# A change to a kernel

A Trainium2 kernel in Tile. Each change is traced through the code before it is run; then its result is given, and at the end why.

## The inputs

From the reference program:

~~~python
kernel_name = 'mk_macaron_d2_jaxref_r8_f4e529'
~~~

The reference program's inputs, by name, type and shape:

~~~text
L0_attn_x: float32 [8, 256, 128]
L0_attn_W_dq: float32 [128, 32]
L0_attn_W_uq: float32 [32, 128]
L0_attn_W_dkv: float32 [128, 32]
L0_attn_W_uk: float32 [32, 128]
L0_attn_W_uv: float32 [32, 128]
L0_attn_W_o: float32 [128, 128]
L0_ffn_norm_weight: float32 [128]
L0_ffn_router_weight: float32 [8, 128]
L0_ffn_gate_up_weight: float32 [8, 704, 128]
L0_ffn_down_weight: float32 [8, 128, 352]
L0_ffn_residual_alpha: float32 []
L1_attn_gate_W: float32 [1152, 128]
L1_attn_value_W: float32 [128, 128]
L1_attn_gamma: float32 [128]
L1_attn_beta: float32 [128]
L1_ffn_W_r: float32 [128, 128]
L1_ffn_W_k: float32 [128, 128]
L1_ffn_W_v: float32 [128, 128]
L1_ffn_mu_r: float32 [128]
L1_ffn_mu_k: float32 [128]
~~~

## The kernel

This version passes the check below.

~~~python
from contextlib import ExitStack
import concourse.bass as bass
import concourse.tile as tile
from concourse import mybir
from concourse.masks import make_identity
from concourse._compat import with_exitstack
F32 = mybir.dt.float32
BF16 = mybir.dt.bfloat16
AF = mybir.ActivationFunctionType
ALU = mybir.AluOpType
AX = mybir.AxisListType
PSUM = bass.MemoryType.PSUM
P = 128
NG = 4
GT = 4
S = 256
E = 8
HID = 352
CH = ((0, 128), (128, 128), (256, 96))
NH = 16
DK = 8
DC = 32
SHIFTS = (0, -32, -16, -4, -1, 1, 4, 16, 32)
PAD = 32
NEG = -1e30
LN_EPS = 1e-5
RMS_EPS = 1e-6
@with_exitstack
def tile_macaron(ctx: ExitStack, tc: tile.TileContext, a: dict, out: bass.AP):
    nc = tc.nc
    const = ctx.enter_context(tc.tile_pool(name="const", bufs=1))
    wk = ctx.enter_context(tc.tile_pool(name="wk", bufs=2))
    ps_tp = ctx.enter_context(tc.tile_pool(name="ps_tp", bufs=2, space=PSUM))
    def ctile(name, shape, dtype=F32):
        return const.tile(shape, dtype, tag=name, name=name)
    x = [ctile(f"x{g}", [P, GT, P]) for g in range(NG)]
    xv = a["x"].rearrange("(g t p) d -> g p t d", p=P, t=GT)
    nc.sync.dma_start(out=x[0], in_=xv[0])
    norm_w = ctile("norm_w", [P, 1])
    nc.scalar.dma_start(out=norm_w, in_=a["norm_w"])
    router = ctile("router", [P, E])
    nc.scalar.dma_start(out=router, in_=a["routerT"])
    ha = ctile("ha", [P, 1])
    nc.scalar.dma_start(out=ha, in_=a["alpha"].partition_broadcast(P))
    gu = [ctile(f"gu{e}", [P, 2 * HID]) for e in range(E)]
    dw = [ctile(f"dw{e}", [P, len(CH), P]) for e in range(E)]
    for e in range(E):
        nc.sync.dma_start(out=gu[e], in_=a["guT"][e])
        nc.scalar.dma_start(
            out=dw[e][:, 0:2, :], in_=a["dwT"][e, 0:256, :].rearrange("(c p) d -> p c d", p=P)
        )
        nc.scalar.dma_start(out=dw[e][0:96, 2, :], in_=a["dwT"][e, 256:352, :])
        if e < NG - 1:
            nc.sync.dma_start(out=x[e + 1], in_=xv[e + 1])
    wd = ctile("wd", [P, 2 * DC])
    nc.sync.dma_start(out=wd[:, 0:DC], in_=a["W_dq"])
    nc.sync.dma_start(out=wd[:, DC : 2 * DC], in_=a["W_dkv"])
    wu = ctile("wu", [2 * DC, P])
    nc.sync.dma_start(out=wu[0:DC, :], in_=a["W_uq"])
    nc.sync.dma_start(out=wu[DC : 2 * DC, :], in_=a["W_uk"])
    wuv = ctile("wuv", [2 * DC, P])
    nc.sync.dma_start(out=wuv[DC : 2 * DC, :], in_=a["W_uv"])
    wo = ctile("wo", [P, P])
    nc.sync.dma_start(out=wo, in_=a["W_o"])
    wr = ctile("wr", [P, P])
    nc.sync.dma_start(out=wr, in_=a["WrT"])
    wkk = ctile("wkk", [P, P])
    nc.sync.dma_start(out=wkk, in_=a["WkT"])
    wv = ctile("wv", [P, P])
    nc.sync.dma_start(out=wv, in_=a["WvT"])
    mu_r = ctile("mu_r", [P, 1])
    nc.sync.dma_start(out=mu_r, in_=a["mu_r"])
    mu_k = ctile("mu_k", [P, 1])
    nc.sync.dma_start(out=mu_k, in_=a["mu_k"])
    vw = ctile("vw", [P, P])
    nc.sync.dma_start(out=vw, in_=a["valueT"])
    gw = ctile("gw", [P, len(SHIFTS) * P])
    nc.sync.dma_start(out=gw, in_=a["gateT"])
    gamma = ctile("gamma", [P, P])
    nc.sync.dma_start(out=gamma, in_=a["gamma"].partition_broadcast(P))
    beta = ctile("beta", [P, P])
    nc.sync.dma_start(out=beta, in_=a["beta"].partition_broadcast(P))
    ident = ctile("ident", [P, P])
    make_identity(nc, ident)
    ident_b = ctile("ident_b", [P, P], BF16)
    nc.vector.tensor_copy(ident_b, ident)
    lower = ctile("lower", [P, E, E])
    nc.gpsimd.memset(lower, 1.0)
    nc.gpsimd.affine_select(
        out=lower, in_=lower, compare_op=ALU.is_gt, fill=0.0, base=0,
        pattern=[[1, E], [-1, E]], channel_multiplier=0,
    )
    mask_q = ctile("mask_q", [P, 4, P], BF16)
    nc.gpsimd.memset(mask_q, 0.0)
    nc.gpsimd.affine_select(
        out=mask_q, in_=mask_q, compare_op=ALU.is_ge, fill=NEG, base=0,
        pattern=[[0, 4], [-1, P]], channel_multiplier=1,
    )
    mask_k = ctile("mask_k", [P, 4, P], BF16)
    nc.gpsimd.memset(mask_k, 0.0)
    nc.gpsimd.affine_select(
        out=mask_k, in_=mask_k, compare_op=ALU.is_ge, fill=NEG, base=0,
        pattern=[[0, 4], [1, P]], channel_multiplier=-1,
    )
    onerow = ctile("onerow", [P, 1])
    nc.vector.tensor_reduce(
        out=onerow, in_=ident.rearrange("p (j r) -> p j r", r=32)[:, :, DK], axis=AX.X, op=ALU.add
    )
    nc.vector.tensor_scalar(ha, ha, -0.5, 2.0, ALU.max, ALU.min)
    nc.vector.tensor_scalar(ha, ha, 0.5, None, ALU.mult)
    wup = ctile("wup", [2 * DC, NH, 32])
    nc.gpsimd.memset(wup, 0.0)
    nc.vector.tensor_copy(wup[:, :, 0:DK], wu.rearrange("p (h d) -> p h d", d=DK))
    mpad = [[ctile(f"mpad{b}{q}", [P, 4, 4, 32]) for q in range(2)] for b in range(2)]
    for row in mpad:
        for m in row:
            nc.gpsimd.memset(m, 0.0)
    def stats(src, moe=False):
        st = wk.tile([P, GT, 6], F32, tag="st", name="st", bufs=3)
        mv = wk.tile([P, GT, 2], F32, tag="mv", name="mv", bufs=3)
        for t in range(GT):
            nc.vector.bn_stats(st[:, t, :], src[:, t, :])
        for t in range(GT):
            nc.vector.bn_aggr(mv[:, t, :], st[:, t, :])
        n = 2 if moe else 1
        vv = wk.tile([P, n, GT], F32, tag=f"vv{n}", name="vv", bufs=3)
        nc.vector.tensor_scalar(vv[:, 0, :], mv[:, :, 1], LN_EPS, None, ALU.add)
        if moe:
            nc.vector.tensor_scalar(
                vv[:, 1, :], mv[:, :, 1], 1.0 + RMS_EPS, LN_EPS * RMS_EPS, ALU.mult, ALU.add
            )
        sd = wk.tile([P, n, GT], F32, tag=f"sd{n}", name="sd", bufs=3)
        nc.scalar.activation(sd, vv, AF.Sqrt)
        rs = wk.tile([P, n, GT], F32, tag=f"rs{n}", name="rs", bufs=3)
        nc.vector.reciprocal(rs, sd)
        return mv, rs
    def normalise(dst, src, mv, rs, k=0):
        for t in range(GT):
            nc.vector.tensor_scalar(
                dst[:, t, :], src[:, t, :], mv[:, t, 0:1], rs[:, k, t : t + 1],
                ALU.subtract, ALU.mult,
            )
    def transposed(src, n=GT):
        pt = ps_tp.tile([P, GT, P], F32, tag="tp", name="pt")
        for t in range(n):
            nc.tensor.transpose(pt[:, t, :], src[:, t, :], ident)
        return pt
    def layer_norm_T(g):
        mv, rs = stats(x[g])
        y = wk.tile([P, GT, P], F32, tag="y", name="y")
        normalise(y, x[g], mv, rs)
        return transposed(y)
    def moe_prep(g):
        mv, rs = stats(x[g], moe=True)
        n = wk.tile([P, GT, P], F32, tag="n", name="n")
        normalise(n, x[g], mv, rs, 1)
        pt = transposed(n)
        nT = wk.tile([P, GT * P], F32, tag="nT", name="nT")
        nc.scalar.activation(nT, pt.rearrange("p t d -> p (t d)"), AF.Copy, scale=norm_w)
        y = wk.tile([P, GT, P], F32, tag="y", name="y")
        normalise(y, x[g], mv, rs, 0)
        nc.vector.scalar_tensor_tensor(x[g], y, 0.5, x[g], ALU.mult, ALU.add)
        pl = ps_tp.tile([P, GT, E], F32, tag="tp", name="pl")
        for t in range(GT):
            nc.tensor.matmul(
                pl[:, t, :], lhsT=nT[:, bass.ts(t, P)], rhs=router, start=True, stop=True
            )
        mx = wk.tile([P, GT, 1], F32, tag="mx", name="mx")
        nc.vector.tensor_reduce(out=mx, in_=pl, axis=AX.X, op=ALU.max)
        lg = wk.tile([P, GT, E], F32, tag="lg", name="lg")
        nc.vector.tensor_tensor(lg, pl, mx.to_broadcast([P, GT, E]), ALU.subtract)
        ex = wk.tile([P, GT, E], F32, tag="ex", name="ex")
        nc.scalar.activation(ex, lg, AF.Exp)
        shape = [P, GT, E, E]
        other = ex.unsqueeze(2).to_broadcast(shape)
        own = ex.unsqueeze(3).to_broadcast(shape)
        gt = wk.tile(shape, F32, tag="gt", name="gt")
        nc.vector.tensor_tensor(gt, other, own, ALU.is_gt)
        eq = wk.tile(shape, F32, tag="eq", name="eq")
        nc.vector.tensor_tensor(eq, other, own, ALU.is_equal)
        nc.vector.tensor_tensor(eq, eq, lower.unsqueeze(1).to_broadcast(shape), ALU.mult)
        nc.vector.tensor_tensor(gt, gt, eq, ALU.add)
        rank = wk.tile([P, GT, E], F32, tag="rank", name="rank")
        nc.vector.tensor_reduce(out=rank, in_=gt, axis=AX.X, op=ALU.add)
        top = wk.tile([P, GT, E], F32, tag="top", name="top")
        nc.vector.scalar_tensor_tensor(top, rank, 2.0, ex, ALU.is_lt, ALU.mult)
        sm = wk.tile([P, GT, 1], F32, tag="sm", name="sm")
        nc.vector.tensor_reduce(out=sm, in_=top, axis=AX.X, op=ALU.add)
        ri = wk.tile([P, GT, 1], F32, tag="ri", name="ri")
        nc.vector.reciprocal(ri, sm)
        nc.vector.tensor_scalar(ri, ri, ha, None, ALU.mult)
        comb = wk.tile([P, GT, E], F32, tag="comb", name="comb")
        nc.vector.tensor_tensor(comb, top, ri.to_broadcast([P, GT, E]), ALU.mult)
        return nT, comb
    def moe_body(g, prepared, ps):
        nT, comb = prepared
        def down(e, h):
            po = ps.tile([P, GT, P], F32, tag="dn", name="po", bufs=2)
            for t in range(GT):
                for c, (_, k) in enumerate(CH):
                    nc.tensor.matmul(
                        po[:, t, :], lhsT=h[:k, c, bass.ts(t, P)], rhs=dw[e][:k, c, :],
                        start=(c == 0), stop=(c == len(CH) - 1),
                    )
            for t in range(GT):
                nc.vector.scalar_tensor_tensor(
                    x[g][:, t, :], po[:, t, :], comb[:, t, e : e + 1], x[g][:, t, :],
                    ALU.mult, ALU.add,
                )
        before = None
        for e in range(E):
            h = wk.tile([P, len(CH), GT * P], F32, tag="w8", name="h")
            for c, (c0, k) in enumerate(CH):
                pg = ps.tile([P, GT * P], F32, tag="mm", name="pg", bufs=4)
                nc.tensor.matmul(
                    pg[:k, :], lhsT=gu[e][:, c0 : c0 + k], rhs=nT, start=True, stop=True
                )
                pu = ps.tile([P, GT * P], F32, tag="mm", name="pu", bufs=4)
                nc.tensor.matmul(
                    pu[:k, :], lhsT=gu[e][:, HID + c0 : HID + c0 + k], rhs=nT,
                    start=True, stop=True,
                )
                sg = wk.tile([P, GT * P], F32, tag="w1", name="sg", bufs=3)
                nc.scalar.activation(sg[:k, :], pg[:k, :], AF.Silu)
                nc.vector.tensor_tensor(h[:k, c, :], sg[:k, :], pu[:k, :], ALU.mult)
            if before is not None:
                down(*before)
            before = (e, h)
        down(*before)
    def attn_prep(g):
        pt = layer_norm_T(g)
        yT = wk.tile([P, GT * P], F32, tag="nT", name="yT")
        nc.scalar.copy(yT, pt.rearrange("p t d -> p (t d)"))
        return yT
    def attn_body(g, yT, ps):
        def proj():
            return ps_tp.tile([P, GT * P], F32, tag="tp", name="pj")
        pc = proj()
        nc.tensor.matmul(pc[: 2 * DC, :], lhsT=wd, rhs=yT, start=True, stop=True)
        cT = wk.tile([2 * DC, GT * P], F32, tag="cT", name="cT")
        nc.scalar.copy(cT, pc[: 2 * DC, :])
        qT = wk.tile([P, 4, GT * P], F32, tag="qT", name="qT")
        kT = wk.tile([P, 4, GT * P], F32, tag="kT", name="kT")
        for hg in range(4):
            pq = proj()
            nc.tensor.matmul(
                pq, lhsT=wup[0:DC, 4 * hg : 4 * hg + 4, :].rearrange("p j r -> p (j r)"),
                rhs=cT[0:DC, :], start=True, stop=True,
            )
            nc.scalar.copy(qT[:, hg, :], pq)
            pk = proj()
            nc.tensor.matmul(
                pk, lhsT=wup[DC : 2 * DC, 4 * hg : 4 * hg + 4, :].rearrange("p j r -> p (j r)"),
                rhs=cT[DC : 2 * DC, :], start=True, stop=True,
            )
            nc.vector.tensor_scalar(kT[:, hg, :], pk, onerow, None, ALU.add)
        va = wk.tile([P, GT, NH, 32], F32, tag="va", name="va")
        nc.gpsimd.memset(va[:, :, :, DK:32], 1.0)
        pv = proj()
        for t in range(GT):
            nc.tensor.matmul(
                pv[:, bass.ts(t, P)], lhsT=cT[DC : 2 * DC, bass.ts(t, P)],
                rhs=wuv[DC : 2 * DC, :], start=True, stop=True,
            )
        nc.vector.tensor_copy(
            va[:, :, :, 0:DK], pv.rearrange("p (t h d) -> p t h d", h=NH, d=DK)
        )
        def scores(jp, rows, rt, cols, ct, mask):
            sc = ps.tile([P, 2, 4, P], F32, tag="sc", name="sc", bufs=2)
            if mask is not None:
                for jj in range(2):
                    nc.tensor.matmul(sc[:, jj], lhsT=ident_b, rhs=mask, start=True, stop=False)
            for hg in range(4):
                for jj in range(2):
                    r = slice(32 * (2 * jp + jj), 32 * (2 * jp + jj) + 32)
                    nc.tensor.matmul(
                        sc[:, jj, hg, :],
                        lhsT=rows[r, hg, bass.ts(rt, P)], rhs=cols[r, hg, bass.ts(ct, P)],
                        start=(mask is None), stop=(mask is None or hg == 3),
                    )
            return sc
        def greatest(b):
            t0, t1 = 2 * b, 2 * b + 1
            m0, m1 = mpad[b]
            tmp = wk.tile([P, 2, 4, 4], F32, tag="mtmp", name="mtmp")
            for jp in range(2):
                js = slice(2 * jp, 2 * jp + 2)
                def take(dst, sc):
                    nc.vector.tensor_reduce(out=dst, in_=sc, axis=AX.X, op=ALU.max, negate=True)
                take(m0[:, :, js, DK].rearrange("p h j -> p j h"), scores(jp, qT, t0, kT, t0, mask_q))
                take(tmp[:, 0, js, :], scores(jp, qT, t1, kT, t0, None))
                take(tmp[:, 1, js, :], scores(jp, qT, t1, kT, t1, mask_q))
            nc.vector.tensor_tensor(
                m1[:, :, :, DK].rearrange("p h j -> p j h"), tmp[:, 0], tmp[:, 1], ALU.min
            )
            for h2 in range(2):
                pm = ps_tp.tile([P, 2, 2, P], F32, tag="tp", name="pm")
                for i in range(2):
                    for q in range(2):
                        nc.tensor.transpose(
                            pm[:, i, q, :],
                            mpad[b][q][:, 2 * h2 + i].rearrange("p j r -> p (j r)"), ident,
                        )
                dst = qT[:, 2 * h2 : 2 * h2 + 2, b * S : (b + 1) * S]
                nc.vector.tensor_tensor(
                    dst, dst, pm.rearrange("p i q n -> p i (q n)"), ALU.add
                )
        def attend(b):
            t0, t1 = 2 * b, 2 * b + 1
            po = ps.tile([P, 4, S], F32, tag="po", name="po", bufs=1)
            def probs(dst, jp, kt, qt, mask):
                sc = scores(jp, kT, kt, qT, qt, mask)
                nc.scalar.activation(dst, sc, AF.Exp, scale=DK ** -0.5)
            def values(jp, ep0, ep1):
                for hg in range(4):
                    for t, ep, q in ((t0, ep0, slice(0, S)), (t1, ep1, slice(P, S))):
                        for jj in range(2):
                            j = 2 * jp + jj
                            nc.tensor.matmul(
                                po[32 * j : 32 * j + 32, hg, q],
                                lhsT=va[:, t, 4 * hg + j, :], rhs=ep[:, jj, hg, :],
                                start=(t == t0), stop=(t == t1),
                            )
            waiting = None
            for jp in range(2):
                ep0 = wk.tile([P, 2, 4, S], F32, tag="w8", name="ep0")
                ep1 = wk.tile([P, 2, 4, P], F32, tag="ep1", name="ep1")
                probs(ep0[:, :, :, 0:P], jp, t0, t0, mask_k)
                probs(ep0[:, :, :, P:S], jp, t0, t1, None)
                if waiting is not None:
                    values(*waiting)
                probs(ep1, jp, t1, t1, mask_k)
                waiting = (jp, ep0, ep1)
            values(*waiting)
            av = wk.tile([P, 4, S], F32, tag="av", name="av")
            nc.scalar.copy(av[:, 0:2, :], po[:, 0:2, :])
            nc.vector.tensor_copy(av[:, 2:4, :], po[:, 2:4, :])
            return av
        def project(b, av):
            o = wk.tile([P, 2, P], F32, tag="o", name="o")
            for q in range(2):
                pa = transposed(av[:, :, bass.ts(q, P)]).rearrange("p h (j r) -> p h j r", r=32)
                ri = wk.tile([P, 4, 4, 1], F32, tag="rden", name="rden")
                nc.vector.reciprocal(ri, pa[:, :, :, DK : DK + 1])
                nc.vector.tensor_tensor(
                    o[:, q, :].rearrange("p (h j d) -> p h j d", h=4, d=DK), pa[:, :, :, 0:DK],
                    ri.to_broadcast([P, 4, 4, DK]), ALU.mult,
                )
            pt = transposed(o, 2)
            oT = wk.tile([P, 2, P], F32, tag="oT", name="oT")
            nc.scalar.copy(oT, pt[:, 0:2, :])
            pr = ps_tp.tile([P, 2, P], F32, tag="tp", name="pr")
            for q in range(2):
                nc.tensor.matmul(pr[:, q, :], lhsT=oT[:, q, :], rhs=wo, start=True, stop=True)
            dst = x[g][:, 2 * b : 2 * b + 2, :]
            nc.vector.tensor_tensor(dst, dst, pr, ALU.add)
        greatest(0)
        greatest(1)
        av0 = attend(0)
        av1 = attend(1)
        project(0, av0)
        project(1, av1)
    def mix_prep(g):
        pt = layer_norm_T(g)
        yT = wk.tile([P, 2, S + 1], F32, tag="w6", name="yTs")
        nc.gpsimd.memset(yT[:, :, 0:1], 0.0)
        nc.scalar.copy(yT[:, :, 1 : S + 1], pt.rearrange("p (b t) d -> p b (t d)", b=2))
        now, prev = yT[:, :, 1 : S + 1], yT[:, :, 0:S]
        df = wk.tile([P, 2, S], F32, tag="w5", name="df")
        nc.gpsimd.tensor_tensor(df, now, prev, ALU.subtract)
        xk = wk.tile([P, 2, S], F32, tag="xk", name="xk")
        nc.vector.scalar_tensor_tensor(xk, df, mu_k, prev, ALU.mult, ALU.add)
        xr = wk.tile([P, 2, S], F32, tag="xr", name="xr")
        nc.vector.scalar_tensor_tensor(xr, df, mu_r, prev, ALU.mult, ALU.add)
        return xk, xr
    def mix_body(g, prepared, ps):
        xk, xr = (t.rearrange("p b s -> p (b s)") for t in prepared)
        pk = ps.tile([P, GT * P], F32, tag="mm", name="pk", bufs=4)
        nc.tensor.matmul(pk, lhsT=wkk, rhs=xk, start=True, stop=True)
        pr = ps.tile([P, GT, P], F32, tag="mm", name="pr", bufs=4)
        for t in range(GT):
            nc.tensor.matmul(pr[:, t, :], lhsT=xr[:, bass.ts(t, P)], rhs=wr, start=True, stop=True)
        rk = wk.tile([P, GT * P], F32, tag="w1", name="rk", bufs=3)
        nc.scalar.activation(rk, pk, AF.Relu)
        ka = wk.tile([P, GT * P], F32, tag="w2", name="ka")
        nc.gpsimd.tensor_tensor(ka, rk, rk, ALU.mult)
        r = wk.tile([P, GT, P], F32, tag="w4", name="r")
        nc.scalar.activation(r, pr, AF.Sigmoid)
        pv = ps.tile([P, GT, P], F32, tag="dn", name="pv", bufs=2)
        for t in range(GT):
            nc.tensor.matmul(pv[:, t, :], lhsT=ka[:, bass.ts(t, P)], rhs=wv, start=True, stop=True)
        rv = wk.tile([P, GT, P], F32, tag="w3", name="rv")
        nc.vector.scalar_tensor_tensor(rv, pv, 0.5, r, ALU.mult, ALU.mult)
        nc.gpsimd.tensor_tensor(x[g], x[g], rv, ALU.add)
    def mix_out(g, prepared, ps):
        mix_body(g, prepared, ps)
        nc.sync.dma_start(out=out.rearrange("(g t p) d -> g p t d", p=P, t=GT)[g], in_=x[g])
    def shift_prep(g):
        pt = layer_norm_T(g)
        yT = wk.tile([P, GT * P], F32, tag="nT", name="yT")
        nc.scalar.copy(yT, pt.rearrange("p t d -> p (t d)"))
        return yT
    def shift_body(g, yT, ps):
        pv = ps.tile([P, 2, S], F32, tag="mm", name="pv", bufs=4)
        nc.tensor.matmul(
            pv.rearrange("p b s -> p (b s)"), lhsT=vw, rhs=yT, start=True, stop=True
        )
        vT = wk.tile([P, 2, S + 2 * PAD], F32, tag="w6", name="vT")
        nc.scalar.copy(vT[:, :, PAD : PAD + S], pv)
        nc.scalar.copy(vT[:, :, 0:PAD], pv[:, :, S - PAD : S])
        nc.scalar.copy(vT[:, :, PAD + S : 2 * PAD + S], pv[:, :, 0:PAD])
        acc = {}
        for n, s in enumerate(SHIFTS):
            pg = ps.tile([P, 2, S], F32, tag="mm", name="pgt", bufs=4)
            nc.tensor.matmul(
                pg.rearrange("p b s -> p (b s)"), lhsT=gw[:, bass.ts(n, P)], rhs=yT,
                start=True, stop=True,
            )
            gs = wk.tile([P, 2, S], F32, tag="w1", name="gs", bufs=3)
            nc.scalar.activation(gs, pg, AF.Sigmoid)
            on = "gpsimd" if n % 3 == 1 else "vector"
            eng = getattr(nc, on)
            shifted = vT[:, :, PAD + s : PAD + s + S]
            if on not in acc:
                acc[on] = wk.tile([P, 2, S], F32, tag="w4" if on == "vector" else "w5", name=f"acc_{on}")
                eng.tensor_tensor(acc[on], gs, shifted, ALU.mult)
            else:
                pd = wk.tile([P, 2, S], F32, tag="w2" if on == "vector" else "w3", name=f"pd_{on}")
                eng.tensor_tensor(pd, gs, shifted, ALU.mult)
                eng.tensor_tensor(acc[on], acc[on], pd, ALU.add)
        nc.vector.tensor_tensor(acc["vector"], acc["vector"], acc["gpsimd"], ALU.add)
        po = ps.tile([P, GT, P], F32, tag="dn", name="po", bufs=2)
        flat = acc["vector"].rearrange("p b s -> p (b s)")
        for t in range(GT):
            nc.tensor.transpose(po[:, t, :], flat[:, bass.ts(t, P)], ident)
        mv, rs = stats(po)
        z = wk.tile([P, GT, P], F32, tag="y", name="z")
        normalise(z, po, mv, rs)
        shape = [P, GT, P]
        nc.gpsimd.tensor_tensor(x[g], x[g], beta.unsqueeze(1).to_broadcast(shape), ALU.add)
        nc.vector.tensor_tensor(z, z, gamma.unsqueeze(1).to_broadcast(shape), ALU.mult)
        nc.vector.tensor_tensor(x[g], x[g], z, ALU.add)
    stages = [
        (moe_prep, moe_body),
        (attn_prep, attn_body),
        (moe_prep, moe_body),
        (mix_prep, mix_body),
        (shift_prep, shift_body),
        (mix_prep, mix_out),
    ]
    todo = [(s, g) for s in range(len(stages)) for g in range(NG)]
    ready = stages[0][0](0)
    pool = None
    for i, (s, g) in enumerate(todo):
        now = ready
        if i + 1 < len(todo):
            s1, g1 = todo[i + 1]
            ready = stages[s1][0](g1)
        if g == 0 and s in (0, 1, 2):
            if pool is not None:
                pool.close()
            pool = ExitStack()
            ps = pool.enter_context(tc.tile_pool(name=f"ps{s}", bufs=2, space=PSUM))
        stages[s][1](g, now, ps)
    pool.close()
def kernel(**inputs):
    import numpy as np
    import concourse.bacc as bacc
    from concourse.bass_utils import run_bass_kernel_spmd
    def given(name):
        return np.asarray(inputs[name])
    host = {
        "x": given("L0_attn_x").reshape(-1, P),
        "W_dq": given("L0_attn_W_dq"),
        "W_dkv": given("L0_attn_W_dkv"),
        "W_uq": given("L0_attn_W_uq"),
        "W_uk": given("L0_attn_W_uk"),
        "W_uv": given("L0_attn_W_uv"),
        "W_o": given("L0_attn_W_o"),
        "norm_w": given("L0_ffn_norm_weight").reshape(P, 1),
        "routerT": given("L0_ffn_router_weight").T,
        "guT": given("L0_ffn_gate_up_weight").transpose(0, 2, 1),
        "dwT": given("L0_ffn_down_weight").transpose(0, 2, 1),
        "alpha": given("L0_ffn_residual_alpha").reshape(1),
        "gateT": given("L1_attn_gate_W").T,
        "valueT": given("L1_attn_value_W").T,
        "gamma": given("L1_attn_gamma"),
        "beta": given("L1_attn_beta"),
        "WrT": given("L1_ffn_W_r").T,
        "WkT": given("L1_ffn_W_k").T,
        "WvT": given("L1_ffn_W_v").T,
        "mu_r": given("L1_ffn_mu_r").reshape(P, 1),
        "mu_k": given("L1_ffn_mu_k").reshape(P, 1),
    }
    nc = bacc.Bacc("TRN2", target_bir_lowering=False, num_devices=1)
    arrays, args = {}, {}
    for name, v in host.items():
        v = np.ascontiguousarray(v)
        arrays[f"in_{name}"] = v
        args[name] = nc.dram_tensor(
            f"in_{name}", v.shape, mybir.dt.from_np(v.dtype), kind="ExternalInput"
        ).ap()
    out = nc.dram_tensor("out_0", (NG * GT * P, P), F32, kind="ExternalOutput").ap()
    with tile.TileContext(nc) as tc:
        tile_macaron(tc, args, out)
    r = run_bass_kernel_spmd(nc, [arrays], core_ids=[0])
    return r.results[0]["out_0"].reshape(8, S, P)
~~~

## The check

Each version is built for the chip and then run in the instruction-level simulator with its race detector on. The run must end, and the outputs must be finite and agree with the reference within bounds. A version can fail by a data race, a semaphore race, a deadlock, NaN or inf, wrong values, a read of memory that it has not written, or a refusal by the build. The simulator fills memory that was never written with NaN and refuses most reads of bytes that still belong to an earlier tile. Tile gives a tile its slot at its first write; tiles of one tag take their slots in the order in which the code first writes them, while other ready work may be reordered; a deadlock over slots is found when the kernel is built.

## Change 1, to the kernel above

~~~diff
--- before.py
+++ after.py
@@ -6,17 +6,25 @@
 from concourse._compat import with_exitstack
 F32 = mybir.dt.float32
 BF16 = mybir.dt.bfloat16
+F16 = mybir.dt.float16
+I32 = mybir.dt.int32
+U32 = mybir.dt.uint32
 AF = mybir.ActivationFunctionType
 ALU = mybir.AluOpType
 AX = mybir.AxisListType
 PSUM = bass.MemoryType.PSUM
+DRAM = bass.MemoryType.DRAM
 P = 128
 NG = 4
 GT = 4
 S = 256
 E = 8
 HID = 352
-CH = ((0, 128), (128, 128), (256, 96))
+NT = NG * GT
+NS = 39
+HC = (0, 128, 224)
+FAR = 8192.0
+ROUND = float(2**23)
 NH = 16
 DK = 8
 DC = 32
@@ -31,6 +39,7 @@
     const = ctx.enter_context(tc.tile_pool(name="const", bufs=1))
     wk = ctx.enter_context(tc.tile_pool(name="wk", bufs=2))
     ps_tp = ctx.enter_context(tc.tile_pool(name="ps_tp", bufs=2, space=PSUM))
+    dram = ctx.enter_context(tc.tile_pool(name="dram", bufs=1, space=DRAM))
     def ctile(name, shape, dtype=F32):
         return const.tile(shape, dtype, tag=name, name=name)
     x = [ctile(f"x{g}", [P, GT, P]) for g in range(NG)]
@@ -42,16 +51,17 @@
     nc.scalar.dma_start(out=router, in_=a["routerT"])
     ha = ctile("ha", [P, 1])
     nc.scalar.dma_start(out=ha, in_=a["alpha"].partition_broadcast(P))
-    gu = [ctile(f"gu{e}", [P, 2 * HID]) for e in range(E)]
-    dw = [ctile(f"dw{e}", [P, len(CH), P]) for e in range(E)]
+    gu = ctile("gu", [P, E, 2 * HID])
+    dw = ctile("dw", [P, E, len(HC), P])
+    nc.gpsimd.memset(dw[0:32, :, 2, :], 0.0)
+    for g in range(1, NG):
+        nc.sync.dma_start(out=x[g], in_=xv[g])
     for e in range(E):
-        nc.sync.dma_start(out=gu[e], in_=a["guT"][e])
+        nc.sync.dma_start(out=gu[:, e, :], in_=a["guT"][e])
         nc.scalar.dma_start(
-            out=dw[e][:, 0:2, :], in_=a["dwT"][e, 0:256, :].rearrange("(c p) d -> p c d", p=P)
-        )
-        nc.scalar.dma_start(out=dw[e][0:96, 2, :], in_=a["dwT"][e, 256:352, :])
-        if e < NG - 1:
-            nc.sync.dma_start(out=x[e + 1], in_=xv[e + 1])
+            out=dw[:, e, 0:2, :], in_=a["dwT"][e, 0:256, :].rearrange("(c p) d -> p c d", p=P)
+        )
+        nc.scalar.dma_start(out=dw[32:P, e, 2, :], in_=a["dwT"][e, 256:352, :])
     wd = ctile("wd", [P, 2 * DC])
     nc.sync.dma_start(out=wd[:, 0:DC], in_=a["W_dq"])
     nc.sync.dma_start(out=wd[:, DC : 2 * DC], in_=a["W_dkv"])
@@ -84,12 +94,43 @@
     make_identity(nc, ident)
     ident_b = ctile("ident_b", [P, P], BF16)
     nc.vector.tensor_copy(ident_b, ident)
-    lower = ctile("lower", [P, E, E])
-    nc.gpsimd.memset(lower, 1.0)
+    before = ctile("before", [P, P], BF16)
+    nc.gpsimd.memset(before, 1.0)
     nc.gpsimd.affine_select(
-        out=lower, in_=lower, compare_op=ALU.is_gt, fill=0.0, base=0,
-        pattern=[[1, E], [-1, E]], channel_multiplier=0,
-    )
+        out=before, in_=before, compare_op=ALU.is_gt, fill=0.0, base=0,
+        pattern=[[1, P]], channel_multiplier=-1,
+    )
+    ones_b = ctile("ones_b", [P, P], BF16)
+    nc.gpsimd.memset(ones_b, 1.0)
+    same_e = ctile("same_e", [P, E], BF16)
+    with nc.allow_low_precision("zeros and ones"):
+        nc.vector.tensor_reduce(
+            out=same_e, in_=ident.rearrange("p (t e) -> p e t", e=E), axis=AX.X, op=ALU.add
+        )
+    earlier = ctile("earlier", [P, NT, E], BF16)
+    nc.gpsimd.tensor_copy(earlier, same_e.unsqueeze(1).to_broadcast([P, NT, E]))
+    nc.gpsimd.affine_select(
+        out=earlier, in_=earlier, compare_op=ALU.is_gt, fill=0.0, base=0,
+        pattern=[[E, NT], [0, E]], channel_multiplier=-1,
+    )
+    iota_r = ctile("iota_r", [P, P], F16)
+    nc.gpsimd.iota(
+        iota_r, pattern=[[1, P]], base=0, channel_multiplier=0, allow_small_or_imprecise_dtypes=True
+    )
+    iota_t = ctile("iota_t", [P, NS])
+    nc.gpsimd.iota(
+        iota_t, pattern=[[1, NS]], base=0, channel_multiplier=0, allow_small_or_imprecise_dtypes=True
+    )
+    iota_e = ctile("iota_e", [P, E])
+    nc.gpsimd.iota(
+        iota_e, pattern=[[1, E]], base=0, channel_multiplier=0, allow_small_or_imprecise_dtypes=True
+    )
+    tok1 = ctile("tok1", [P, NT])
+    nc.gpsimd.iota(
+        tok1, pattern=[[P, NT]], base=1, channel_multiplier=1, allow_small_or_imprecise_dtypes=True
+    )
+    one8 = ctile("one8", [P, E])
+    nc.vector.memset(one8, 1.0)
     mask_q = ctile("mask_q", [P, 4, P], BF16)
     nc.gpsimd.memset(mask_q, 0.0)
     nc.gpsimd.affine_select(
@@ -150,10 +191,13 @@
         y = wk.tile([P, GT, P], F32, tag="y", name="y")
         normalise(y, x[g], mv, rs)
         return transposed(y)
-    def moe_prep(g):
+    def moe_route(g, r):
         mv, rs = stats(x[g], moe=True)
         n = wk.tile([P, GT, P], F32, tag="n", name="n")
         normalise(n, x[g], mv, rs, 1)
+        nc.sync.dma_start(
+            out=r["rows"].rearrange("(g t p) d -> g p t d", p=P, t=GT)[g], in_=n
+        )
         pt = transposed(n)
         nT = wk.tile([P, GT * P], F32, tag="nT", name="nT")
         nc.scalar.activation(nT, pt.rearrange("p t d -> p (t d)"), AF.Copy, scale=norm_w)
@@ -171,62 +215,195 @@
         nc.vector.tensor_tensor(lg, pl, mx.to_broadcast([P, GT, E]), ALU.subtract)
         ex = wk.tile([P, GT, E], F32, tag="ex", name="ex")
         nc.scalar.activation(ex, lg, AF.Exp)
-        shape = [P, GT, E, E]
-        other = ex.unsqueeze(2).to_broadcast(shape)
-        own = ex.unsqueeze(3).to_broadcast(shape)
-        gt = wk.tile(shape, F32, tag="gt", name="gt")
-        nc.vector.tensor_tensor(gt, other, own, ALU.is_gt)
-        eq = wk.tile(shape, F32, tag="eq", name="eq")
-        nc.vector.tensor_tensor(eq, other, own, ALU.is_equal)
-        nc.vector.tensor_tensor(eq, eq, lower.unsqueeze(1).to_broadcast(shape), ALU.mult)
-        nc.vector.tensor_tensor(gt, gt, eq, ALU.add)
-        rank = wk.tile([P, GT, E], F32, tag="rank", name="rank")
-        nc.vector.tensor_reduce(out=rank, in_=gt, axis=AX.X, op=ALU.add)
-        top = wk.tile([P, GT, E], F32, tag="top", name="top")
-        nc.vector.scalar_tensor_tensor(top, rank, 2.0, ex, ALU.is_lt, ALU.mult)
-        sm = wk.tile([P, GT, 1], F32, tag="sm", name="sm")
-        nc.vector.tensor_reduce(out=sm, in_=top, axis=AX.X, op=ALU.add)
-        ri = wk.tile([P, GT, 1], F32, tag="ri", name="ri")
+        for t in range(GT):
+            i = GT * g + t
+            nc.vector.max(r["top"][:, i, :], ex[:, t, :])
+            nc.vector.max_index(r["which"][:, i, :], r["top"][:, i, :], ex[:, t, :])
+    def moe_plan(r, ps):
+        top, which = r["top"], r["which"]
+        sm = wk.tile([P, NT, 1], F32, tag="sm", name="sm")
+        nc.vector.tensor_tensor(sm, top[:, :, 0:1], top[:, :, 1:2], ALU.add)
+        ri = wk.tile([P, NT, 1], F32, tag="ri", name="ri")
         nc.vector.reciprocal(ri, sm)
         nc.vector.tensor_scalar(ri, ri, ha, None, ALU.mult)
-        comb = wk.tile([P, GT, E], F32, tag="comb", name="comb")
-        nc.vector.tensor_tensor(comb, top, ri.to_broadcast([P, GT, E]), ALU.mult)
-        return nT, comb
-    def moe_body(g, prepared, ps):
-        nT, comb = prepared
-        def down(e, h):
-            po = ps.tile([P, GT, P], F32, tag="dn", name="po", bufs=2)
-            for t in range(GT):
-                for c, (_, k) in enumerate(CH):
-                    nc.tensor.matmul(
-                        po[:, t, :], lhsT=h[:k, c, bass.ts(t, P)], rhs=dw[e][:k, c, :],
-                        start=(c == 0), stop=(c == len(CH) - 1),
-                    )
+        nc.vector.tensor_tensor(r["w"], top[:, :, 0:2], ri.to_broadcast([P, NT, 2]), ALU.mult)
+        wf = wk.tile([P, 2, NT, 1], F32, tag="wf", name="wf")
+        nc.vector.tensor_copy(wf, which[:, :, 0:2].rearrange("p t c -> p c t").unsqueeze(3))
+        shape = [P, 2, NT, E]
+        oh = wk.tile(shape, F32, tag="oh", name="oh")
+        nc.vector.tensor_tensor(
+            oh, wf.to_broadcast(shape), iota_e.unsqueeze(1).unsqueeze(1).to_broadcast(shape),
+            ALU.is_equal,
+        )
+        m = wk.tile([P, NT * E], BF16, tag="m", name="m")
+        nc.vector.tensor_tensor(
+            m.rearrange("p (t e) -> p t e", e=E), oh[:, 0], oh[:, 1], ALU.add
+        )
+        pc = ps_tp.tile([P, P], F32, tag="tp", name="pc")
+        nc.tensor.matmul(pc, lhsT=m, rhs=ones_b, start=True, stop=True)
+        sums = wk.tile([P, P], BF16, tag="sums", name="sums")
+        nc.scalar.copy(sums, pc)
+        pn = ps_tp.tile([P, E], F32, tag="tp", name="pn")
+        nc.tensor.matmul(pn, lhsT=sums, rhs=same_e, start=True, stop=True)
+        pp = ps.tile([P, NT, E], F32, tag="dn", name="pp", bufs=1)
+        flat = pp.rearrange("p t e -> p (t e)")
+        nc.tensor.matmul(flat, lhsT=before, rhs=m, start=True, stop=False)
+        nc.tensor.matmul(
+            flat, lhsT=sums, rhs=earlier.rearrange("p t e -> p (t e)"), start=False, stop=True
+        )
+        nt = wk.tile([P, E], F32, tag="nt", name="nt")
+        nc.vector.tensor_scalar(nt, pn, 63.5, 1.0 / P, ALU.add, ALU.mult)
+        nc.vector.tensor_scalar(nt, nt, ROUND, ROUND, ALU.add, ALU.subtract)
+        end = wk.tile([P, E], F32, tag="end", name="end")
+        nc.vector.tensor_tensor_scan(end, one8, nt, 0.0, ALU.mult, ALU.add)
+        base = wk.tile([P, E], F32, tag="base", name="base")
+        nc.vector.tensor_tensor(base, end, nt, ALU.subtract)
+        nc.vector.tensor_scalar(base, base, float(P), None, ALU.mult)
+        le = wk.tile([1, NS, E - 1], F32, tag="le", name="le")
+        nc.vector.tensor_tensor(
+            le, iota_t[0:1, :].unsqueeze(2).to_broadcast([1, NS, E - 1]),
+            end[0:1, 0 : E - 1].unsqueeze(1).to_broadcast([1, NS, E - 1]), ALU.is_ge,
+        )
+        ef = wk.tile([1, NS], F32, tag="ef", name="ef")
+        nc.vector.tensor_reduce(out=ef, in_=le, axis=AX.X, op=ALU.add)
+        nc.vector.tensor_copy(r["expert"], ef)
+        slot = wk.tile([P, NT, E], F32, tag="slot", name="slot")
+        nc.vector.tensor_tensor(
+            slot, pp, base.unsqueeze(1).to_broadcast([P, NT, E]), ALU.add
+        )
+        nc.vector.tensor_tensor(
+            oh, oh, slot.unsqueeze(1).to_broadcast(shape), ALU.mult
+        )
+        s = wk.tile([P, 2 * NT], F32, tag="s", name="s")
+        nc.vector.tensor_reduce(
+            out=s, in_=oh.rearrange("p c t e -> p (c t) e"), axis=AX.X, op=ALU.add
+        )
+        tl = wk.tile([P, 2 * NT], F32, tag="tl", name="tl")
+        nc.vector.tensor_scalar(tl, s, -63.5, 1.0 / P, ALU.add, ALU.mult)
+        nc.vector.tensor_scalar(tl, tl, ROUND, ROUND, ALU.add, ALU.subtract)
+        row = wk.tile([P, 2 * NT], F32, tag="row", name="row")
+        nc.vector.scalar_tensor_tensor(row, tl, -float(P), s, ALU.mult, ALU.add)
+        pi = ps.tile([P, 2, NS], F32, tag="h", name="pi", bufs=1)
+        for c in range(2):
+            for t in range(NT):
+                i = NT * c + t
+                at = wk.tile([P, P], F16, tag="at", name="at", bufs=3)
+                nc.vector.tensor_scalar(at, iota_r, row[:, i : i + 1], None, ALU.is_equal)
+                val = wk.tile([P, NS], F16, tag="val", name="val", bufs=3)
+                nc.vector.tensor_scalar(
+                    val, iota_t, tl[:, i : i + 1], tok1[:, t : t + 1], ALU.is_equal, ALU.mult
+                )
+                nc.tensor.matmul(
+                    pi[:, c, :], lhsT=at, rhs=val, start=(t == 0), stop=(t == NT - 1)
+                )
+        both = wk.tile([P, NS], F32, tag="both", name="both")
+        nc.vector.tensor_reduce(
+            out=both, in_=pi.rearrange("p c s -> p s c"), axis=AX.X, op=ALU.add
+        )
+        nc.vector.tensor_scalar(r["take"], both, -1.0, 0.0, ALU.add, ALU.max)
+        second = wk.tile([P, NS], F32, tag="second", name="second")
+        nc.vector.tensor_scalar(second, pi[:, 1, :], 0.0, float(NT * P), ALU.is_gt, ALU.mult)
+        none = wk.tile([P, NS], F32, tag="none", name="none")
+        nc.vector.tensor_scalar(none, both, 0.0, FAR, ALU.is_equal, ALU.mult)
+        nc.vector.scalar_tensor_tensor(second, both, -1.0, second, ALU.add, ALU.add)
+        nc.vector.tensor_tensor(r["put"], second, none, ALU.add)
+    def moe_experts(r, ps):
+        held = {}
+        def fetch(b):
+            k = min(4, NS - 4 * b)
+            xs = wk.tile([P, GT, P], F32, tag="w1", name="xs", bufs=3)
+            for j in range(k):
+                i = 4 * b + j
+                nc.gpsimd.indirect_dma_start(
+                    out=xs[:, j, :], out_offset=None, in_=r["rows"],
+                    in_offset=bass.IndirectOffsetOnAxis(ap=r["take"][:, i : i + 1], axis=0),
+                )
+            pt = transposed(xs, k)
+            nT = wk.tile([P, GT * P], F32, tag="nT", name="nT")
+            nc.scalar.activation(
+                nT[:, : k * P], pt.rearrange("p t d -> p (t d)")[:, : k * P], AF.Copy, scale=norm_w
+            )
+            held[b] = nT
+        def up(i):
+            nT = held[i // 4][:, bass.ts(i % 4, P)]
+            e = nc.tensor.value_load(r["expert"][0:1, i : i + 1], min_val=0, max_val=E - 1)
+            w = gu[:, bass.ds(e, 1), :].rearrange("p o h -> p (o h)")
+            pg = ps.tile([P, HID], F32, tag="g", name="pg")
+            nc.tensor.matmul(pg, lhsT=nT, rhs=w[:, 0:HID], start=True, stop=True)
+            pu = ps.tile([P, HID], F32, tag="u", name="pu")
+            nc.tensor.matmul(pu, lhsT=nT, rhs=w[:, HID : 2 * HID], start=True, stop=True)
+            sg = wk.tile([P, HID], F32, tag="w3", name="sg")
+            nc.scalar.activation(sg, pg, AF.Silu)
+            h = wk.tile([P, HID], F32, tag="w4", name="h")
+            nc.vector.tensor_tensor(h, sg, pu, ALU.mult)
+            return e, h
+        def turn(e, h):
+            ph = ps.tile([P, len(HC), P], F32, tag="h", name="ph", bufs=1)
+            for c, c0 in enumerate(HC):
+                nc.tensor.transpose(ph[:, c, :], h[:, c0 : c0 + P], ident)
+            hT = wk.tile([P, len(HC), P], F32, tag="w5", name="hT")
+            nc.scalar.copy(hT, ph)
+            return e, hT
+        def down(i, e, hT):
+            po = ps.tile([P, P], F32, tag="dn", name="po", bufs=1)
+            w = dw[:, bass.ds(e, 1), :, :].rearrange("p o c d -> p (o c) d")
+            for c in range(len(HC)):
+                nc.tensor.matmul(
+                    po, lhsT=hT[:, c, :], rhs=w[:, c, :], start=(c == 0), stop=(c == len(HC) - 1)
+                )
+            ys = wk.tile([P, P], F32, tag="ys", name="ys", bufs=3)
+            nc.vector.tensor_copy(ys, po)
+            put = nc.gpsimd.indirect_dma_start(
+                out=r["back"], in_=ys, in_offset=None,
+                out_offset=bass.IndirectOffsetOnAxis(ap=r["put"][:, i : i + 1], axis=0),
+                bounds_check=2 * NT * P - 1, oob_is_err=False,
+            )
+            r["puts"].append(put)
+        fetch(0)
+        upped, turned = {}, {}
+        for i in range(NS + 2):
+            if i % 4 == 0 and i + 4 < NS:
+                fetch(i // 4 + 1)
+            if i < NS:
+                upped[i] = up(i)
+            if 0 <= i - 1 < NS:
+                turned[i - 1] = turn(*upped.pop(i - 1))
+            if i - 2 >= 0:
+                down(i - 2, *turned.pop(i - 2))
+    def moe_add(g, r):
+        src = r["back"].rearrange("(c g t p) d -> g c p t d", c=2, p=P, t=GT)
+        for c in range(2):
+            back = wk.tile([P, GT, P], F32, tag="w2", name="back")
+            load = nc.sync.dma_start(out=back, in_=src[g, c])
+            for put in r["puts"]:
+                tc.add_manual_dep(
+                    load.ins, put.ins.name,
+                    mybir.DependencyInfo(mybir.DependencyClass.Sync, mybir.DependencyReason.DATA),
+                    reason="rows of all tiles",
+                )
             for t in range(GT):
                 nc.vector.scalar_tensor_tensor(
-                    x[g][:, t, :], po[:, t, :], comb[:, t, e : e + 1], x[g][:, t, :],
+                    x[g][:, t, :], back[:, t, :], r["w"][:, GT * g + t, c : c + 1], x[g][:, t, :],
                     ALU.mult, ALU.add,
                 )
-        before = None
-        for e in range(E):
-            h = wk.tile([P, len(CH), GT * P], F32, tag="w8", name="h")
-            for c, (c0, k) in enumerate(CH):
-                pg = ps.tile([P, GT * P], F32, tag="mm", name="pg", bufs=4)
-                nc.tensor.matmul(
-                    pg[:k, :], lhsT=gu[e][:, c0 : c0 + k], rhs=nT, start=True, stop=True
-                )
-                pu = ps.tile([P, GT * P], F32, tag="mm", name="pu", bufs=4)
-                nc.tensor.matmul(
-                    pu[:k, :], lhsT=gu[e][:, HID + c0 : HID + c0 + k], rhs=nT,
-                    start=True, stop=True,
-                )
-                sg = wk.tile([P, GT * P], F32, tag="w1", name="sg", bufs=3)
-                nc.scalar.activation(sg[:k, :], pg[:k, :], AF.Silu)
-                nc.vector.tensor_tensor(h[:k, c, :], sg[:k, :], pu[:k, :], ALU.mult)
-            if before is not None:
-                down(*before)
-            before = (e, h)
-        down(*before)
+    def moe(n):
+        r = {
+            "puts": [],
+            "rows": dram.tile([NT * P, P], F32, name=f"rows{n}", tag=f"rows{n}"),
+            "back": dram.tile([2 * NT * P, P], F32, name=f"back{n}", tag=f"back{n}"),
+        }
+        for name, shape, dtype in (
+            ("top", [P, NT, 8], F32), ("which", [P, NT, 8], U32), ("w", [P, NT, 2], F32),
+            ("take", [P, NS], U32), ("put", [P, NS], U32), ("expert", [1, NS], I32),
+        ):
+            r[name] = ctile(f"{name}{n}", shape, dtype)
+        with tc.tile_pool(name=f"psm{n}", bufs=2, space=PSUM) as ps:
+            for g in range(NG):
+                moe_route(g, r)
+            moe_plan(r, ps)
+            moe_experts(r, ps)
+        for g in range(NG):
+            moe_add(g, r)
     def attn_prep(g):
         pt = layer_norm_T(g)
         yT = wk.tile([P, GT * P], F32, tag="nT", name="yT")
@@ -237,7 +414,7 @@
             return ps_tp.tile([P, GT * P], F32, tag="tp", name="pj")
         pc = proj()
         nc.tensor.matmul(pc[: 2 * DC, :], lhsT=wd, rhs=yT, start=True, stop=True)
-        cT = wk.tile([2 * DC, GT * P], F32, tag="cT", name="cT")
+        cT = wk.tile([2 * DC, GT * P], F32, tag="xk", name="cT")
         nc.scalar.copy(cT, pc[: 2 * DC, :])
         qT = wk.tile([P, 4, GT * P], F32, tag="qT", name="qT")
         kT = wk.tile([P, 4, GT * P], F32, tag="kT", name="kT")
@@ -254,7 +431,7 @@
                 rhs=cT[DC : 2 * DC, :], start=True, stop=True,
             )
             nc.vector.tensor_scalar(kT[:, hg, :], pk, onerow, None, ALU.add)
-        va = wk.tile([P, GT, NH, 32], F32, tag="va", name="va")
+        va = wk.tile([P, GT, NH, 32], F32, tag="va", name="va", bufs=1)
         nc.gpsimd.memset(va[:, :, :, DK:32], 1.0)
         pv = proj()
         for t in range(GT):
@@ -440,29 +617,20 @@
         nc.gpsimd.tensor_tensor(x[g], x[g], beta.unsqueeze(1).to_broadcast(shape), ALU.add)
         nc.vector.tensor_tensor(z, z, gamma.unsqueeze(1).to_broadcast(shape), ALU.mult)
         nc.vector.tensor_tensor(x[g], x[g], z, ALU.add)
-    stages = [
-        (moe_prep, moe_body),
-        (attn_prep, attn_body),
-        (moe_prep, moe_body),
-        (mix_prep, mix_body),
-        (shift_prep, shift_body),
-        (mix_prep, mix_out),
-    ]
-    todo = [(s, g) for s in range(len(stages)) for g in range(NG)]
-    ready = stages[0][0](0)
-    pool = None
-    for i, (s, g) in enumerate(todo):
-        now = ready
-        if i + 1 < len(todo):
-            s1, g1 = todo[i + 1]
-            ready = stages[s1][0](g1)
-        if g == 0 and s in (0, 1, 2):
-            if pool is not None:
-                pool.close()
-            pool = ExitStack()
-            ps = pool.enter_context(tc.tile_pool(name=f"ps{s}", bufs=2, space=PSUM))
-        stages[s][1](g, now, ps)
-    pool.close()
+    def stages(name, *parts):
+        todo = [(part, g) for part in parts for g in range(NG)]
+        with tc.tile_pool(name=name, bufs=2, space=PSUM) as ps:
+            ready = todo[0][0][0](0)
+            for i, ((_, body), g) in enumerate(todo):
+                now = ready
+                if i + 1 < len(todo):
+                    (prep, _), g1 = todo[i + 1]
+                    ready = prep(g1)
+                body(g, now, ps)
+    moe(0)
+    stages("psa", (attn_prep, attn_body))
+    moe(1)
+    stages("pst", (mix_prep, mix_body), (shift_prep, shift_body), (mix_prep, mix_out))
 def kernel(**inputs):
     import numpy as np
     import concourse.bacc as bacc
~~~

### Trace

1. The diff in order.
   - Constants: `NT`=16, `NS`=39, `HC`=(0,128,224), `FAR`=8192, `ROUND`=2^23, and a DRAM pool.
   - Weights merge into `gu` [P,8,704] and `dw` [P,8,3,128]; rows 0:32 of the third chunk of `dw` are zeroed.
   - `lower` gives way to `before`, `ones_b`, `same_e`, `earlier`, the iotas, `tok1` and `one8`.
   - `moe_prep` becomes `moe_route`, which writes `rows`, `top` and `which`.
   - New `moe_plan` computes slots and the `take`, `put` and `expert` tables. New `moe_experts` gathers, multiplies and scatters. New `moe_add` loads `back` and adds it to `x`.
   - `cT` moves to tag `xk`; `va` gets one buffer.
   - The driver becomes `moe`, `stages`, `moe`, `stages`.

2. PSUM banks. `tp` takes 2. In `psm`, `g` takes 2 (352·4 = 1408 bytes, one bank each), `u` 2, `h` 1 and `dn` 1, so the total is 8. In `psa`, `sc` is 4096 bytes, 2 banks × 2 buffers, and `po` takes 2: 6 + 2 = 8. In `pst`, `mm` 4 and `dn` 2 also make 8. All three fit.

3. Does SBUF grow past its limit? `gu` and `dw` hold the same bytes as their old lists. New constants and tables are near 5 KiB; new `wk` tags are about a dozen KiB at most. Removed are `gt` and `eq` (4 KiB), `cT` (4 KiB), one `va` (8 KiB) and small tiles. The removed bytes slightly exceed the new ones, so SBUF does not grow, and no sum is needed.

4. Third weight chunk. `h` columns 224:352 are transposed, so partitions 0:32 repeat columns 224:256. `nc.gpsimd.memset(dw[0:32, :, 2, :], 0.0)` cancels them, and `dw[32:P, e, 2, :]` holds rows 256:352. The split is correct and every byte is written.

5. Counting. `m` has two ones per token. `pc` gives counts per (t,e), at most 128, exact in BF16. `pn` sums them per expert. `before[p,j]` is 1 for j > p, an exclusive prefix inside a token tile. `earlier` keeps 8t > 8t'+e', that is t > t'. So `pp` is the number of earlier assignments to that expert.

6. Tile count. `nt` is round((n+63.5)/128): n=0 gives 0.496 to 0, n=1 gives 0.504 to 1, n=128 gives 1.496 to 1, n=129 gives 1.504 to 2. This is the ceiling. Every argument is at least zero, so adding 2^23 lands where fp32 spacing is 1. The sum of ceilings is at most floor((4096+8·127)/128) = 39 = `NS`.

7. Is the same rounding right for `tl`? The lines are `nc.vector.tensor_scalar(tl, s, -63.5, 1.0 / P, ALU.add, ALU.mult)` and `nc.vector.tensor_scalar(tl, tl, ROUND, ROUND, ALU.add, ALU.subtract)`. The Trainium skill's VectorE page states that compute is FP32 internally. For s=128 the argument is 0.504, giving 1; for s=127 it is 0.496, giving 0.
   For s=0 the argument is −63.5/128 = −0.496. The sum 2^23 − 0.496 lies below 2^23, where fp32 spacing is 0.5. The nearest value is 2^23 − 0.5, so the subtraction returns −0.5, not 0.
   For s=31 the argument is −32.5/128 = −0.2539, nearer −0.5 than 0, so again −0.5. For s=32 it is −0.246, which gives 0. Hence slots 0 to 31 receive `tl` = −0.5.

8. Consequence in the table. `row` = −128·(−0.5)+s = 64+s, from 64 to 95. `val` compares `iota_t` with −0.5: integers 0 to 38 never match, so `val` is all zero. No matmul puts these tokens into `pi`. Column 0, rows 0 to 31 of `pi` remain zero.
   `both` is 0 there; `take` = max(−1,0) = 0, a valid row. `none` = 8192, `second` = −1, and `put` = 8191. `bounds_check=2 * NT * P - 1` is 4095 with `oob_is_err=False`, so those writes are skipped.

9. Who holds slots 0 to 31? `base` for the first expert with any assignment is 0, and its first 32 assignments take slots 0 to 31. With 4096 assignments over at most 39 tiles, the first occupied expert has at least one. Slot 0 is therefore always occupied, whatever the routing.

10. Who writes the matching rows of `back`? Only the scatter in `down` writes `r["back"]`; nothing zeroes the tile. `put` reaches only rows whose assignment entered `pi`. The rows for slots 0 to 31 are never written. `moe_add` then loads all 4096 rows: `load = nc.sync.dma_start(out=back, in_=src[g, c])`. Never-written bytes are NaN; if the load went through, `scalar_tensor_tensor` would multiply them by `r["w"]` and add the product to `x[g]`. No later line replaces those values.

11. Can the loads overtake the scatters instead? Each load has a Sync dependency on every `put`, which covers completion. `rows` is written in `moe_route` before the gathers and tracked as one tile. No race appears in these lines.

12. Software pipeline. At i=0 `fetch(1)` fills the second `nT`; at i=4 `fetch(2)` reuses the slot of `held[0]`, last read at i=3. A middle trip i=20 fetches block 6 while block 5 is in use. At i=32 `fetch(9)` has k=3; at i=36 the guard 40 < 39 is false. Trip 40 runs `down(38)`. `h` and `dn` with one buffer are each consumed before the next first write, so there is no slot cycle.

13. Operand rules. `pi` closes group c=0 before c=1 starts in that bank; the start clears bits, not data, as the Trainium skill's PSUM page says. The three transposes in `ph` accumulate nothing. The gpsimd additions touch SBUF or DRAM only. `tok1` reaches 2048, exact in F16. Register offsets for `gu` and `dw` are bounded by 0 and 7. Nothing printed suggests a refusal.

14. Weighing. The rounding of negative `tl` is certain on every schedule and leaves up to 32 rows of `back` unwritten in the first MoE. The first fault met is the load of those never-written DRAM rows in `moe_add`; NaN in `x` would be its sequel if the load went through, and if the rows were finite the values would be wrong. The forecast is a read of unwritten memory, with the NaN label as the near alternative.

Verdict before the run: it reads memory that it has not written, or goes out of bounds (chance of passing: 5 in 100).

### Result

The version produced NaN or inf.

~~~text
NonfiniteError: back0_188 has 2432 nan elements, 3.7109375%
~~~

## Trying a fix

Steps 7 to 10 found it. The 2432 NaN elements of `back0_188` are 19 rows of 128, 3.7109375% of one [128, 4, 128] load: part of the 32 rows whose slots got `tl` = -0.5. `ROUND` must keep slightly negative sums where fp32 spacing is 1.

~~~diff
--- before.py
+++ after.py
@@ -25,5 +25,5 @@
 HC = (0, 128, 224)
 FAR = 8192.0
-ROUND = float(2**23)
+ROUND = float(3 * 2**22)
 NH = 16
 DK = 8
~~~

With `ROUND` at 12582912, both -0.496 and 1.504 are added where fp32 spacing is 1, so slots 0 to 31 get tile 0 and every assignment reaches `put`. The ceilings in `nt` stay as they were, and no space changes. The remaining risk is a fault the NaN hid: the values, the second `moe`, or an ordering between the `rows` stores and the gathers. The 19 rows fit the known arithmetic, which favours a pass. Chance of passing: 88 in 100.

The patched version passed the check.

The run confirms the cause, and that no second fault within the check was hidden behind the NaN; the patched version was not run on a chip. The patch cures the fault: `tl` now comes out as a whole tile number for every slot. It gives up no overlap and no part of the change. `nt` uses the same constant and keeps its ceilings, so no other place needs mending.

## Why change 1 failed

The rule is the spacing of fp32: adding and subtracting 2^23 is sure to give the nearest integer only where the sum stays between 2^23 and 2^24, where the spacing is 1; just below 2^23 the spacing is 0.5, and the result may be a half. It rests on the code's arithmetic and the VectorE page's fp32 compute. Before the change every expert ran on every token, with no rounded slot and no scatter. A chip would be harmed too: the skipped rows would hold old DRAM bytes (not run).

The trace in hindsight. Step 7 decided the case by testing `tl` at s=0, 31 and 32 after step 6 had cleared the same rounding for `nt`, whose arguments are never negative. Steps 8 to 10 carried it to the unwritten rows.

Only the report differs: step 14 put a read of unwritten memory first and NaN as its sequel, whereas the checker reported NaN in the buffer that this load reads.

Recounted, and holding: 8191 against 4095; the bound of 39 tiles; 8 PSUM banks; `fetch(9)` with k=3 at i=32.

The results settle the doubt whether any other line fills the skipped rows before the load: none does. Step 11 named no second fault, and the patched version passes with the same dependencies.

To carry over. When a change rounds by adding and subtracting a large constant, check whether an argument can be negative, and test fractional ones: with 2^23 a sum just below it lands on a 0.5 grid. Then follow a missed index match to any scatter that silently skips rows of an unfilled buffer.
